# Re-ordering the tail of the second attention layer: spare PSUM banks and SBUF for the last row transposes, and filler matmuls on TensorE

A Trainium2 kernel in raw Bass, reviewed for correctness before it was run.

## The reference

~~~python
import numpy as np
import jax
import jax.numpy as jnp
def _softmax(x, axis=-1):
    return jax.nn.softmax(x, axis=axis)
def _gelu(x):
    return jax.nn.gelu(x, approximate=True)
def _silu(x):
    return jax.nn.silu(x)
def _sigmoid(x):
    return jax.nn.sigmoid(x)
def _layernorm(x, axis=-1, eps=1e-05):
    m = jnp.mean(x, axis=axis, keepdims=True)
    v = jnp.var(x, axis=axis, keepdims=True)
    return (x - m) / jnp.sqrt(v + eps)
def _scatter_add(tgt, idx, src, axis=0):
    return tgt.at[idx].add(src)
def _segment_sum(src, seg, n):
    return jax.ops.segment_sum(src, seg, n)
kernel_name = 'mk_hybrid_d1_jaxref_r4_4eb8dd'
def setup_inputs(seed: int=0):
    np.random.seed(seed)
    _w = jnp.asarray
    def _L0_attn_a_setup():
        import jax, jax.numpy as jnp
        import numpy as np
        import math
        NUM_HEADS = 16
        D_MODEL = 256
        B, T = (1, 1024)
        key = jax.random.key(seed)
        kx, kq, kk, kv, ko = jax.random.split(key, 5)
        s = 1.0 / math.sqrt(D_MODEL)
        return {'x': jax.random.normal(kx, (B, T, D_MODEL), dtype=jnp.float32), 'Wq': jax.random.normal(kq, (D_MODEL, D_MODEL), dtype=jnp.float32) * s, 'Wk': jax.random.normal(kk, (D_MODEL, D_MODEL), dtype=jnp.float32) * s, 'Wv': jax.random.normal(kv, (D_MODEL, D_MODEL), dtype=jnp.float32) * s, 'Wo': jax.random.normal(ko, (D_MODEL, D_MODEL), dtype=jnp.float32) * s}
    _L0_attn_a_in = _L0_attn_a_setup()
    def _L0_attn_b_setup():
        import jax, jax.numpy as jnp
        import numpy as np
        DIM = 256
        B, S = (8, 512)
        LN_EPS = 1e-05
        key = jax.random.key(seed)
        k1, k2, k3 = jax.random.split(key, 3)
        x = jax.random.normal(k1, (B, S, DIM), dtype=jnp.float32)
        w_qkv = jax.random.normal(k2, (3 * DIM, DIM), dtype=jnp.float32) * np.sqrt(2.0 / (DIM + 3 * DIM))
        w_fc = jax.random.normal(k3, (DIM, DIM), dtype=jnp.float32) * np.sqrt(2.0 / (DIM + DIM))
        b_fc = jnp.zeros((DIM,), dtype=jnp.float32)
        gamma = jnp.ones((DIM,), dtype=jnp.float32)
        beta = jnp.zeros((DIM,), dtype=jnp.float32)
        return {'x': x, 'w_qkv': w_qkv, 'w_fc': w_fc, 'b_fc': b_fc, 'gamma': gamma, 'beta': beta}
    _L0_attn_b_in = _L0_attn_b_setup()
    def _L0_ffn_setup():
        import jax, jax.numpy as jnp
        import numpy as np
        B, S, D = (1, 512, 256)
        I = 512
        E = 8
        K = 2
        LIMIT = 7.0
        ALPHA = 1.702
        EPS = 1e-05
        def _swiglu(h):
            x_glu = jnp.minimum(h[..., ::2], LIMIT)
            x_lin = jnp.clip(h[..., 1::2], -LIMIT, LIMIT)
            return x_glu * jax.nn.sigmoid(ALPHA * x_glu) * (x_lin + 1.0)
        def _moe(t, gate_w, gate_b, mlp1_w, mlp1_b, mlp2_w, mlp2_b):
            T = t.shape[0]
            logits = t @ gate_w + gate_b
            top_v, top_i = jax.lax.top_k(logits, K)
            probs = jax.nn.softmax(top_v, axis=-1)
            w = jnp.zeros((T, E), t.dtype).at[jnp.arange(T)[:, None], top_i].set(probs)
            def body(acc, ew):
                w1, b1, w2, b2, we = ew
                h = _swiglu(t @ w1 + b1)
                y = h @ w2 + b2
                return (acc + we[:, None] * y, None)
            acc0 = jnp.zeros((T, t.shape[1]), t.dtype)
            acc, _ = jax.lax.scan(body, acc0, (mlp1_w, mlp1_b, mlp2_w, mlp2_b, w.T))
            return acc
        key = jax.random.key(seed)
        ks = jax.random.split(key, 4)
        s = 0.02
        return {'x': jax.random.normal(ks[0], (B, S, D), jnp.float32), 'norm_scale': jnp.ones((D,), jnp.float32), 'gate_w': jax.random.normal(ks[1], (D, E), jnp.float32) * s, 'gate_b': jnp.zeros((E,), jnp.float32), 'mlp1_w': jax.random.normal(ks[2], (E, D, 2 * I), jnp.float32) * s, 'mlp1_b': jnp.zeros((E, 2 * I), jnp.float32), 'mlp2_w': jax.random.normal(ks[3], (E, I, D), jnp.float32) * s, 'mlp2_b': jnp.zeros((E, D), jnp.float32)}
    _L0_ffn_in = _L0_ffn_setup()
    _d = {'L0_attn_a_x': _L0_attn_a_in['x'], 'L0_attn_a_Wq': _L0_attn_a_in['Wq'], 'L0_attn_a_Wk': _L0_attn_a_in['Wk'], 'L0_attn_a_Wv': _L0_attn_a_in['Wv'], 'L0_attn_a_Wo': _L0_attn_a_in['Wo'], 'L0_attn_b_w_qkv': _L0_attn_b_in['w_qkv'], 'L0_attn_b_w_fc': _L0_attn_b_in['w_fc'], 'L0_attn_b_b_fc': _L0_attn_b_in['b_fc'], 'L0_attn_b_gamma': _L0_attn_b_in['gamma'], 'L0_attn_b_beta': _L0_attn_b_in['beta'], 'L0_ffn_norm_scale': _L0_ffn_in['norm_scale'], 'L0_ffn_gate_w': _L0_ffn_in['gate_w'], 'L0_ffn_gate_b': _L0_ffn_in['gate_b'], 'L0_ffn_mlp1_w': _L0_ffn_in['mlp1_w'], 'L0_ffn_mlp1_b': _L0_ffn_in['mlp1_b'], 'L0_ffn_mlp2_w': _L0_ffn_in['mlp2_w'], 'L0_ffn_mlp2_b': _L0_ffn_in['mlp2_b']}
    _x0 = _d['L0_attn_a_x']
    _d['L0_attn_a_x'] = jax.random.normal(jax.random.fold_in(jax.random.key(seed), 1), (4, 1024, 256), dtype=_x0.dtype)
    del _x0
    return _d
def reference(L0_attn_a_x, L0_attn_a_Wq, L0_attn_a_Wk, L0_attn_a_Wv, L0_attn_a_Wo, L0_attn_b_w_qkv, L0_attn_b_w_fc, L0_attn_b_b_fc, L0_attn_b_gamma, L0_attn_b_beta, L0_ffn_norm_scale, L0_ffn_gate_w, L0_ffn_gate_b, L0_ffn_mlp1_w, L0_ffn_mlp1_b, L0_ffn_mlp2_w, L0_ffn_mlp2_b):
    def _L0_attn_a_ref(x, Wq, Wk, Wv, Wo):
        import jax, jax.numpy as jnp
        import numpy as np
        import math
        NUM_HEADS = 16
        D_MODEL = 256
        B, T = (1, 1024)
        Bx, Tx, D = x.shape
        H = NUM_HEADS
        dk = D // H
        q = (x @ Wq.T).reshape(Bx, Tx, H, dk)
        k = (x @ Wk.T).reshape(Bx, Tx, H, dk)
        v = (x @ Wv.T).reshape(Bx, Tx, H, dk)
        scores = jnp.einsum('bthd,bshd->bhts', q, k) / math.sqrt(dk)
        causal_mask = jnp.triu(jnp.ones((Tx, Tx), dtype=bool), k=1)
        scores = jnp.where(causal_mask, jnp.float32(-jnp.inf), scores).astype(jnp.float32)
        attn = jax.nn.softmax(scores, axis=-1)
        out = jnp.einsum('bhts,bshd->bthd', attn, v).reshape(Bx, Tx, D)
        return out @ Wo.T
    def _L0_attn_b_ref(x, w_qkv, w_fc, b_fc, gamma, beta):
        import jax, jax.numpy as jnp
        import numpy as np
        DIM = 256
        B, S = (8, 512)
        LN_EPS = 1e-05
        scaling = DIM ** (-0.5)
        qkv = jnp.einsum('bsd,ed->bse', x, w_qkv)
        q, k, v = jnp.split(qkv, 3, axis=-1)
        att = jax.nn.softmax(jnp.einsum('bqd,bkd->bqk', q, k) * scaling, axis=-1)
        y = jnp.einsum('bqk,bvd->bqd', att, v)
        y = jnp.einsum('bqd,ed->bqe', y, w_fc) + b_fc
        h = x + y
        mu = jnp.mean(h, axis=-1, keepdims=True)
        var = jnp.var(h, axis=-1, keepdims=True)
        return (h - mu) * jax.lax.rsqrt(var + LN_EPS) * gamma + beta
    def _L0_ffn_ref(x, norm_scale, gate_w, gate_b, mlp1_w, mlp1_b, mlp2_w, mlp2_b):
        import jax, jax.numpy as jnp
        import numpy as np
        B, S, D = (1, 512, 256)
        I = 512
        E = 8
        K = 2
        LIMIT = 7.0
        ALPHA = 1.702
        EPS = 1e-05
        def _swiglu(h):
            x_glu = jnp.minimum(h[..., ::2], LIMIT)
            x_lin = jnp.clip(h[..., 1::2], -LIMIT, LIMIT)
            return x_glu * jax.nn.sigmoid(ALPHA * x_glu) * (x_lin + 1.0)
        def _moe(t, gate_w, gate_b, mlp1_w, mlp1_b, mlp2_w, mlp2_b):
            T = t.shape[0]
            logits = t @ gate_w + gate_b
            top_v, top_i = jax.lax.top_k(logits, K)
            probs = jax.nn.softmax(top_v, axis=-1)
            w = jnp.zeros((T, E), t.dtype).at[jnp.arange(T)[:, None], top_i].set(probs)
            def body(acc, ew):
                w1, b1, w2, b2, we = ew
                h = _swiglu(t @ w1 + b1)
                y = h @ w2 + b2
                return (acc + we[:, None] * y, None)
            acc0 = jnp.zeros((T, t.shape[1]), t.dtype)
            acc, _ = jax.lax.scan(body, acc0, (mlp1_w, mlp1_b, mlp2_w, mlp2_b, w.T))
            return acc
        Bx, Sx, Dx = x.shape
        ms = jnp.mean(x * x, axis=-1, keepdims=True)
        t = (x * jax.lax.rsqrt(ms + EPS) * norm_scale).reshape(Bx * Sx, Dx)
        y = _moe(t, gate_w, gate_b, mlp1_w, mlp1_b, mlp2_w, mlp2_b)
        return x + y.reshape(Bx, Sx, Dx)
    x = L0_attn_a_x
    x = x + _L0_attn_a_ref(_layernorm(x, axis=-1), L0_attn_a_Wq, L0_attn_a_Wk, L0_attn_a_Wv, L0_attn_a_Wo)
    x = x + _L0_ffn_ref(_layernorm(x, axis=-1), L0_ffn_norm_scale, L0_ffn_gate_w, L0_ffn_gate_b, L0_ffn_mlp1_w, L0_ffn_mlp1_b, L0_ffn_mlp2_w, L0_ffn_mlp2_b)
    x = x + _L0_attn_b_ref(_layernorm(x, axis=-1), L0_attn_b_w_qkv, L0_attn_b_w_fc, L0_attn_b_b_fc, L0_attn_b_gamma, L0_attn_b_beta)
    x = x + _L0_ffn_ref(_layernorm(x, axis=-1), L0_ffn_norm_scale, L0_ffn_gate_w, L0_ffn_gate_b, L0_ffn_mlp1_w, L0_ffn_mlp1_b, L0_ffn_mlp2_w, L0_ffn_mlp2_b)
    return x
_drawn_inputs = setup_inputs
def setup_inputs(seed=0):
    import zlib
    import numpy as np
    out = dict(_drawn_inputs(seed))
    spreads = {'L0_attn_b_b_fc': (0.0, 0.8),
     'L0_attn_b_gamma': (1.0, 0.2),
     'L0_attn_b_beta': (0.0, 0.1),
     'L0_ffn_norm_scale': (1.0, 0.6),
     'L0_ffn_gate_b': (0.0, 0.1),
     'L0_ffn_mlp1_b': (0.0, 0.1),
     'L0_ffn_mlp2_b': (0.0, 0.1)}
    factors = {}
    for name, (base, spread) in spreads.items():
        noise = np.random.default_rng([zlib.crc32(name.encode()), seed]).standard_normal(out[name].shape)
        drawn = base * np.exp(spread * noise) if base else spread * noise
        out[name] = jnp.asarray(drawn.astype(out[name].dtype))
    for name, factor in factors.items():
        out[name] = (out[name] * factor).astype(out[name].dtype)
    return out
~~~

## The kernel before

This version passed the check below.

Parts that the change does not touch are left out, as marked.

~~~python
from contextlib import ExitStack
import concourse.bass as bass
from concourse import mybir
F32 = mybir.dt.float32
BF16 = mybir.dt.bfloat16
I32 = mybir.dt.int32
I16 = mybir.dt.int16
ALU = mybir.AluOpType
ACT = mybir.ActivationFunctionType
AX = mybir.AxisListType
P = 128
B, S, D = 4, 1024, 256
T = B * S
NT = T // P
KD = D // P
EPS = 1e-5
H, DK = 16, 16
HG = 4
U = B * H // HG
QB = S // P
PAD = 32
ROUND = 1.5 * 2 ** 23
NEG = -1e30
Q_PART = (0, 0, 0, 1, 1, 2)
K_PART = (0, 1, 2, 0, 1, 0)
Q_RUNS = ((0, 0, 3), (3, 1, 2), (5, 2, 1))
ROWS = len(Q_PART) * DK
MROWS = 3
LOADS = 16 * 2 * len(Q_RUNS)
E, I = 8, 512
KI = I // P
LIMIT, ALPHA = 7.0, 1.702
MT = 2 * T // P + E - 1
SLOTS = MT * P
# ... lines 35 to 55 left out
class Mem:
    def __init__(self, nc, ctx, tag="", spent=None, whole=None):
        self.nc, self.ctx, self.tag, self.spent, self.whole = nc, ctx, tag, spent, whole
    def sb(self, name, shape, dt=F32):
        return self.ctx.enter_context(self.nc.sbuf_tensor(self.tag + name, shape, dt))
    def ps(self, name, shape, dt=F32):
        return self.ctx.enter_context(self.nc.psum_tensor(self.tag + name, shape, dt))
    def sem(self, name):
        s = self.ctx.enter_context(self.nc.semaphore(self.tag + name))
# ... lines 65 to 68 left out
    def pool_dma_sem(self, name):
        return self.whole.enter_context(self.nc.semaphore(self.tag + name))
# ... lines 71 to 78 left out
WARM = 14
def project_qkv(nc, mem, g, x_dram, qk_dram):
    CH = T // 512
# ... lines 82 to 118 left out
    with nc.Block(no_gpsimd_drain=True) as block:
# ... lines 120 to 167 left out
        def _(act):
            def root(c, s):
                act.wait_ge(mv_done, c + 1)
                act.activation(std[:, s, :], mv[:, s, :, 1], ACT.Sqrt, bias=g["eps"][:, :]).then_inc(std_done, 1)
            def heads_of(c):
                u, runs = {2: (0, Q_RUNS[:1]), 3: (0, Q_RUNS[1:]), 5: (1, Q_RUNS[:1]), 6: (1, Q_RUNS[1:2]), 7: (1, Q_RUNS[2:])}[c]
# ... lines 174 to 180 left out
            def turned(c, s):
                act.wait_ge(t_done, c + 1)
                act.copy(nT[:, s, 1, :], p_t[:, 1, :]).then_inc(nT1_done, 1)
            load_half(act, 1, x_in[0])
            act.wait_ge(g["eps_done"], 1)
            act.activation(trial[:, :], g["eps"][:, :], ACT.Sqrt).then_inc(tried, 1)
            act.wait_ge(mv_front, 1)
            act.activation(std[:, 0, 0:2], mv[:, 0, 0:2, 1], ACT.Sqrt, bias=g["eps"][:, :]).then_inc(std_front, 1)
            act.wait_ge(mv_done, 1)
            act.activation(std[:, 0, 2:4], mv[:, 0, 2:4, 1], ACT.Sqrt, bias=g["eps"][:, :]).then_inc(std_done, 1)
            turned(0, 0)
            def step(c, s, first, last):
# ... lines 193 to 211 left out
        def _(dve):
# ... lines 213 to 256 left out
            def turned(c, s):
                dve.wait_ge(t_done, c + 1)
                dve.tensor_copy(nT[:, s, 0, :], p_t[:, 0, :]).then_inc(nT0_done, 1)
            turned(0, 0)
            def step(c, s, first, last):
# ... lines 262 to 347 left out
MT_ITEM = 2
RING = 3
LAST_RING = 2 * RING
UNIT_ORDER = ("sqsqssqsq6qsqsqsqsqssqsqsqssqqsqsqsq0qsq"
              "sqsqsqsqssqssqqsqsqsqsq2qqsqsqssqqssqq4q"
              "ssq")
LAST_ORDER = "s" * 6 + "6" + "s" * 16 + "0" + "s" * 11 + "2" + "s" * 6 + "4"
# ... lines 355 to 383 left out
def attend_a(nc, mem, g, qk_dram, o_dram):
    items = sn_items()
    NI = len(items)
    AHEAD = 10
    steps = st_steps()
    NS = len(steps)
# ... lines 390 to 395 left out
    OT = [mem.sb("OT", [P, 512])[:, :], g["xs"][:, :, :].rearrange("p s d -> p (s d)")]
# ... lines 397 to 424 left out
    with nc.Block(no_gpsimd_drain=True) as block:
# ... lines 426 to 479 left out
        def _(act):
            def copy_out(u, c):
                act.wait_ge(pv_done, QB * u + (4 if c == 0 else QB))
                if not (isinstance(u, int) and u == 0):
                    act.wait_ge(o_out[c], 16 * u)
# ... lines 485 to 489 left out
            def step(u, s):
                first = is_first(u)
                for i, (kb, h, n, a, b) in enumerate(steps):
# ... lines 493 to 495 left out
                    act.activation(weights(kb, slice(h, h + n), a, b),
                                   key_scores(u, i)[:, 0:n * (b - a)].rearrange("p (n w) -> p n w", n=n),
                                   ACT.Exp, scale=DK ** -0.5).then_inc(exp_done, 1)
                    if i == ends[1] - 2 and not first:
                        copy_out(u - 1, 1)
# ... lines 501 to 621 left out
GROUP = 4
HELD = NT - 5
def out_rows(nc, mem, g, o_dram, t_dram, acc):
    C = DK + 1
    DEEP = 3
# ... lines 627 to 651 left out
    T_GROUPS = 6
# ... lines 653 to 656 left out
    STEPS = NT + 10
    def n_of(j):
        return g["R"][:, j % 8, :]
    def t_of(j):
        return g["R"][:, 8 + j % (T_GROUPS * GROUP), :]
    def x_of(j):
        return g["X"][:, j, :]
    def turned_rows_of(q):
# ... lines 665 to 671 left out
    with nc.Block(no_gpsimd_drain=True) as block:
        @block.sync
        def _(sp):
# ... lines 675 to 698 left out
            load(1)
            sp.dma_start(srep[:, :], g["scale"].partition_broadcast(P)).then_inc(c_in, 16)
            sp.dma_start(gw[:, :, :], g["gate_w"].rearrange("(k p) e -> p k e", p=P)).then_inc(c_in, 16)
            sp.dma_start(g["gb"][:, :], g["gate_b"].partition_broadcast(P)).then_inc(c_in, 16)
# ... lines 703 to 712 left out
        def _(pe):
# ... lines 714 to 738 left out
            def turn(j):
                pe.wait_ge(t_done, j + 1)
                if j >= 2:
                    pe.wait_ge(tT_done, j - 1)
                for k in range(KD):
                    mm = pe.transpose(p_t[:, j % 2, k * P:(k + 1) * P], t_of(j)[:, k * P:(k + 1) * P], g["ident"][:, :])
                mm.then_inc(tp_done, 1)
            def logits(j):
                if j < NT - 2:
                    pe.wait_ge(tT_done, j + 1)
                else:
                    pe.wait_ge(tT_last, j - (NT - 2) + 1)
# ... lines 751 to 768 left out
        def _(act):
# ... lines 770 to 774 left out
            def deviations(c):
                at = slice(GROUP * c, GROUP * (c + 1))
                act.wait_ge(mv_done, c + 1)
                act.activation(root[:, 0, at], g["mv"][:, at, 1], ACT.Sqrt, bias=g["eps"][:, :]).then_inc(root_done, 1)
                act.activation(root[:, 1, at], g["mv"][:, at, 1], ACT.Sqrt, bias=g["eps2"][:, :], scale=1.0 + EPS
                               ).then_inc(root_done, 1)
# ... lines 781 to 787 left out
            def turned(j):
                act.wait_ge(tp_done, j + 1)
                if j >= 2:
                    act.wait_ge(l_done, j - 1)
                act.copy(tT[:, j % 2, :], p_t[:, j % 2, 0:D]).then_inc(tT_done, 1)
            load_sums(act, 0)
            load_values(act, 0, (3,))
# ... lines 795 to 804 left out
        def _(dve):
# ... lines 806 to 819 left out
            def add(j):
                dve.wait_ge(px_done, j + 1)
                dve.tensor_tensor(x_of(j), p_x[:, j % 2, 0:D], x_of(j), ALU.add).then_inc(x_done, 1)
            def statistics(j):
                dve.wait_ge(x_done, j + 1)
# ... lines 825 to 832 left out
            def coefficients(c):
# ... lines 834 to 839 left out
                dve.tensor_tensor(inv[:, 1, at], inv[:, 1, at], root[:, 0, at], ALU.mult).then_inc(coef_done, 1)
            def scaled(j):
                dve.wait_ge(n_done, j + 1)
                if j == 0:
# ... lines 844 to 849 left out
            def add_normal(j):
                dve.tensor_tensor(x_of(j), x_of(j), n_of(j), ALU.add).then_inc(added_last, 1)
            for j in range(STEPS):
                if j < NT:
# ... lines 854 to 867 left out
            for j in (NT - 2, NT - 1):
                dve.wait_ge(tp_done, j + 1)
                dve.wait_ge(l_done, j - 1)
                dve.tensor_copy(tT[:, j % 2, :], p_t[:, j % 2, 0:D]).then_inc(tT_last, 1)
        @block.gpsimd
        def _(pool):
            for j in range(HELD):
                pool.wait_ge(n_done, j + 1)
                pool.tensor_tensor(x_of(j), x_of(j), n_of(j), ALU.add).then_inc(added, 1)
def rank(nc, mem, g, t_dram, w_dram):
    Q = 2 * NT
    QQ = 16
    BOUNDS = (0, 8, 24, 40, 56, 64)
    GROUPS = len(BOUNDS) - 1
    L = mem.sb("L", [P, NT, E])
# ... lines 883 to 917 left out
    with nc.Block(no_gpsimd_drain=True) as block:
# ... lines 919 to 931 left out
        def _(act):
            act.wait_ge(diff_done, 1)
            act.activation(diff[:, 1, :], diff[:, 0, :], ACT.Exp).then_inc(exp_done, 1)
            act.wait_ge(wt_done, 1)
            act.copy(wT[:, :], p_w[0:Q, 0:P]).then_inc(wT_done, 1)
            act.wait_ge(slots_done, 1)
            for k in range(GROUPS):
# ... lines 939 to 1098 left out
def experts(nc, mem, g, t_dram, w_dram, acc, spent, ahead):
# ... lines 1100 to 1122 left out
    with nc.Block(no_gpsimd_drain=True) as block:
# ... lines 1124 to 1154 left out
        def _(pe):
            pe.wait_ge(g["w_in"], 16 * (U + NT // 2))
            def rows(j, s, first):
                pe.wait_ge(xs_in[s], 8 * (j - s) + 16)
                if not first:
                    pe.wait_ge(tT_done, j)
                for k in range(KD):
                    mm = pe.transpose(p_t[:, k * P:(k + 1) * P], xs[:, s, k * P:(k + 1) * P], g["ident"][:, :])
# ... lines 1163 to 1186 left out
            def step(j, s, first, last):
                begins = first and s == 0
                if not begins:
                    e = expert_of(j - 1)
                pe.wait_ge(tT_done, j + 1)
                if not last and not begins:
                    rows(j + 1, 1 - s, False)
# ... lines 1194 to 1204 left out
        def _(act):
            def rows(j, s, first):
                act.wait_ge(tp_done, j + 1)
                if not first:
                    act.wait_ge(l_done, j - 1)
                act.copy(tT[:, s, :], p_t[:, 0:D]).then_inc(tT_done, 1)
            def copy_weights(j, s, first):
                e = act.value_load(g["expert"][0:1, bass.ds(j, 1)], min_val=0, max_val=E - 1)
# ... lines 1213 to 1218 left out
            def result(j, s, first):
                act.wait_ge(yb_done, j + 1)
                act.wait_ge(g["wt_in"][s], 8 * (j - s) + 16)
                if not (isinstance(j, int) and j < 2):
                    act.wait_ge(y_out, 16 * (j - 1))
                act.activation(y[:, s, :], yb[:, s, :], ACT.Copy, scale=wt[:, bass.ds(j, 1)]).then_inc(y_done, 1)
            rows(0, 0, True)
            def step(j, s, first, last):
# ... lines 1227 to 1232 left out
                if not first:
                    act.wait_ge(hid_done, j - 1)
                act.activation(sig[:, s, :], glu[:, s, :], ACT.Sigmoid, scale=ALPHA).then_inc(sig_done, 1)
            in_turn(act, step, 2)
            result(MT - 2, 1, False)
            result(MT - 1, 0, False)
        @block.vector
        def _(dve):
# ... lines 1241 to 1251 left out
            def step(j, s, first, last):
                e = dve.value_load(g["expert"][0:1, bass.ds(j, 1)], min_val=0, max_val=E - 1)
                def columns(t):
                    return t[:, s, :].rearrange("p (c n) -> p c n", c=KI)
                def bias(half):
                    return g["b1"][:, bass.ds(e, 1), half * KI:(half + 1) * KI].rearrange("p e c -> p (e c)").unsqueeze(2
                        ).to_broadcast([P, KI, P])
                dve.wait_ge(g_done, j + 1)
                dve.tensor_tensor(columns(glu), columns(p_g), bias(0), ALU.add).then_inc(g_read, 1)
                dve.wait_ge(g_read, j + 1)
                dve.tensor_scalar(glu[:, s, :], glu[:, s, :], LIMIT, None, ALU.min).then_inc(glu_done, 1)
                if last:
                    result(j - 1, 1 - s, expert_of(j - 1), False)
                dve.wait_ge(l_done, j + 1)
                dve.tensor_tensor(columns(lin), columns(p_l), bias(1), ALU.add).then_inc(l_read, 1)
                dve.wait_ge(l_read, j + 1)
                dve.tensor_scalar(lin[:, s, :], lin[:, s, :], LIMIT, -LIMIT, ALU.min, ALU.max).then_inc(lin_done, 1)
# ... lines 1269 to 1281 left out
def layer_b(nc, mem, g, acc_in, t_dram, acc):
    SCALE = D ** -0.5
# ... lines 1284 to 1307 left out
    IT = 8
    HIDDEN = ({1: (0, 1), 2: (2, 3, 4), 3: (5, 6, 7)}, {1: (0, 1, 2, 3), 2: (4, 5, 6, 7)})
    RESIDUAL = ({2: (0, 1), 3: (2, 3, 4), 4: (5, 6, 7)}, {2: (0, 1, 2), 3: (3, 4, 5), 4: (6, 7)})
    SCALED = ({6: (0, 1), 7: (2, 3)}, {6: (0, 1)})
    c_in, = (mem.sem(s) for s in ("c_in",))
    x_in = [mem.sem(f"x_in{c}") for c in range(NT // 4)]
    ww_done, ww_read, w_done, wa_read, wd_read = (mem.sem(s) for s in ("ww_d", "ww_r", "w_d", "wa_r", "wd_r"))
    st_done, mv_done, root_done, inv_done, coef_done = (
        [mem.sem(f"{s}{i}") for i in range(3)] for s in ("st_d", "mv_d", "root_d", "inv_d", "coef_d"))
    n_done, nb_done, xb_done, hn_done, hg_done, x2_done, n2_done, xn_done, t_done = (
        mem.sem(s) for s in ("n_d", "nb_d", "xb_d", "hn_d", "hg_d", "x2_d", "n2_d", "xn_d", "t_d"))
    ns_done, pv_done, vs_done = (mem.sem(s) for s in ("ns_d", "pv_d", "vs_d"))
    s_done, m_done, e_done, rec_done, mul_done, h_done = (
        mem.sem(s) for s in ("s_d", "m_d", "e_d", "rec_d", "mul_d", "h_d"))
    tp_done, tT_done, l_done = (mem.sem(s) for s in ("tp_d", "tT_d", "l_d"))
    t_out = [mem.pool_dma_sem(f"t_out{s}") for s in range(2)]
    x_out = mem.pool_dma_sem("x_out")
    g["rows_out"] = [(t_out[s], 16 * (NT // 8)) for s in range(2)]
    g["sums_out"] = x_out, 16 * (NT // 4 + 1)
    def n_of(j):
        return g["R"][:, j % 16, :]
    def h_of(j):
        return g["R"][:, 16 + j % 16, :]
    def x_of(j):
        return g["X"][:, j, :]
    def turned_in(p):
        k = p - (NT - QB) // 2
        return p_t[:, :] if k < 0 else p_s[:, k // 2, k % 2, :]
    def turned_to(p):
        k = p - (NT - QB) // 2
        return g["xs"][:, :, :].rearrange("p s d -> p (s d)") if k < 0 else gT[:, k // 2, k % 2 * 512:(k % 2 + 1) * 512]
    def unit(i, b):
        if i == 0:
            return slice(4 * b, 4 * b + 4) if b < 2 else slice(QB * (b - 1), QB * b)
        if b < B - 1:
            return slice(QB * b, QB * (b + 1))
        at = QB * (B - 1) + QB // 2 * (b - B + 1)
        return slice(at, at + QB // 2)
    def unit_of(j):
        return j // QB if j < NT - QB // 2 else B
    def first_unit_of(j):
        return j // 4 if j < QB else j // QB + 1
    def t_of(j):
        return h_of(j) if j < NT // 2 else n_of(j)
    def t_at(c):
        return 16 + 4 * c if 4 * c < NT // 2 else 4 * c % 16
    with nc.Block(no_gpsimd_drain=True) as block:
        @block.sync
        def _(sp):
            def load(c):
                sp.dma_start(g["X"][:, 4 * c:4 * c + 4, :],
                             acc_in[4 * c * P:4 * (c + 1) * P, :].rearrange("(t p) d -> p t d", p=P)
# ... lines 1360 to 1362 left out
            for c in range(2, 4):
                load(c)
            sp.dma_start(bias[:, :], g["b_fc"].partition_broadcast(P)).then_inc(c_in, 16)
            sp.dma_start(bet[:, :], g["beta"].partition_broadcast(P)).then_inc(c_in, 16)
            sp.dma_start(gam[:, :], g["gamma"].partition_broadcast(P)).then_inc(c_in, 16)
            sp.dma_start(srep[:, :], g["scale"].partition_broadcast(P)).then_inc(c_in, 16)
            sp.dma_start(gw[:, :, :], g["gate_w"].rearrange("(k p) e -> p k e", p=P)).then_inc(c_in, 16)
            for c in range(4, NT // 4):
# ... lines 1371 to 1373 left out
            for c in range(NT // 4):
# ... lines 1375 to 1380 left out
                elif c == NT // 4 - 2:
                    sp.wait_ge(x_lifted, 4)
                else:
                    sp.wait_ge(x_last, 1)
# ... lines 1385 to 1389 left out
        def _(pool):
            def add_bias(j):
                pool.wait_ge(w_done, IT * (j // QB) + 4)
                pool.tensor_tensor(n_of(j), n_of(j), bias[:, :], ALU.add).then_inc(nb_done, 1)
            def add_beta(j):
                pool.wait_ge(n_done, j + 1)
                pool.tensor_tensor(x_of(j), x_of(j), bet[:, :], ALU.add).then_inc(xb_done, 1)
            def times_gamma(j):
                pool.wait_ge(hn_done, j + 1)
                pool.tensor_tensor(h_of(j), h_of(j), gam[:, :], ALU.mult).then_inc(hg_done, 1)
            def add_normal(j):
                pool.wait_ge(n2_done, j + 1)
                pool.tensor_tensor(x_of(j), x_of(j), h_of(j), ALU.add).then_inc(xn_done, 1)
            pool.wait_ge(c_in, 80)
            for q in range(QB):
# ... lines 1405 to 1426 left out
        def _(act):
            def deviations(i, b):
                act.wait_ge(mv_done[i], b + 1)
                at = unit(i, b)
                var = g[("mv", "mv2", "mv")[i]][:, at, 1]
                act.activation(root[:, i, at], var, ACT.Sqrt, bias=g["eps"][:, :]).then_inc(root_done[i], 1)
                if i == 2:
                    act.activation(root[:, 3, at], var, ACT.Sqrt, bias=g["eps2"][:, :], scale=1.0 + EPS
# ... lines 1435 to 1441 left out
            def turned(b, i):
                half, k = i // 2, i % 2
                act.wait_ge(w_done, IT * b + i + 1)
                if b >= 2:
                    act.wait_ge(s_done, QB * (b - 1))
                act.activation(nT[:, b % 2, k, half * 512:(half + 1) * 512], p_w[:, i % 2, :], ACT.Copy,
                               accum_out=nsum[:, b % 2, k, half:half + 1]).then_inc(wa_read, 1)
            def keys(b, i):
                half = (i - 4) // 2
                act.wait_ge(w_done, IT * b + i + 1)
                if b >= 1:
                    act.wait_ge(s_done, QB * (b - 1) + 4 * half + 4)
                act.copy(gT[:, 0, half * 512:(half + 1) * 512], p_w[:, 0, :]).then_inc(wa_read, 1)
            def exponential(j):
                s = j % 2
                act.wait_ge(m_done, j + 1)
                if j >= 2:
                    act.wait_ge(mul_done, j - 1)
                scores = p_s[:, s].rearrange("p a b -> p (a b)")
                act.activation(scores, scores, ACT.Exp, bias=small[:, s, 0:1], accum_out=small[:, s, 2:3]
                               ).then_inc(e_done, 1)
            def hidden_normal(j):
                act.wait_ge(coef_done[1], unit_of(j) + 1)
                act.activation(h_of(j), h_of(j), ACT.Identity, scale=inv[:, 1, j:j + 1], bias=shift[:, 1, j:j + 1]
                               ).then_inc(hn_done, 1)
            def second_normal(j):
                act.wait_ge(coef_done[2], 2 * (unit_of(j) + 1))
                act.activation(h_of(j), x_of(j), ACT.Identity, scale=inv[:, 2, j:j + 1],
                               bias=shift[:, 2, j:j + 1]).then_inc(n2_done, 1)
            def turned_rows(p):
                act.wait_ge(tp_done, p + 1)
                if 1 <= p < (NT - QB) // 2:
                    act.wait_ge(l_done, p)
                act.copy(turned_to(p), turned_in(p)).then_inc(tT_done, 1)
            act.activation(table[:, :], g["eps"][:, :], ACT.Sqrt)
            for i, w in enumerate((Mw, Nw)):
                for k in range(KD):
                    act.wait_ge(ww_done, 2 * i + k + 1)
                    act.activation(w[:, k, :], p_w[:, k, 0:D], ACT.Copy, scale=SCALE if i == 0 else 1.0
                                   ).then_inc(ww_read, 1)
            for half in range(2):
                deviations(0, half)
                for q in range(4):
                    normal(4 * half + q)
            for i in range(4):
                turned(0, i)
            keys(0, 4)
            keys(0, 6)
            for b in range(B):
                last, back, front = QB * (b - 2), QB * (b - 1), QB * (b + 1)
                for q in range(QB):
                    exponential(QB * b + q)
                    if q == 0:
                        if b >= 1:
                            keys(b, 6)
                        if b + 1 < B:
                            deviations(0, b + 2)
                    if q < 3 and b >= 2:
                        turned_rows(last // 2 + q + 1)
                    if q == 0 and b >= 1:
                        deviations(1, b - 1)
# ... lines 1503 to 1511 left out
                    if b >= 1:
                        early = 0 if b < B - 1 else 1
                        if q in HIDDEN[early]:
                            for i in HIDDEN[early][q]:
                                hidden_normal(back + i)
                        if q == 5 - early:
                            deviations(2, b - 1)
                        if 6 - early <= q < 8 - early:
                            for i in range(4):
                                second_normal(back + 4 * (q - 6 + early) + i)
                        if q == 7 and b < B - 1:
                            turned_rows(back // 2)
            last, back = QB * (B - 2), QB * (B - 1)
            deviations(1, B - 1)
            turned_rows(last // 2)
            deviations(1, B)
            for i in range(4):
                hidden_normal(back + i)
            turned_rows(last // 2 + 1)
            for i in range(4, QB):
                hidden_normal(back + i)
            turned_rows(last // 2 + 2)
            deviations(2, B - 1)
            for i in range(4):
                second_normal(back + i)
            turned_rows(last // 2 + 3)
            act.wait_ge(lift_done, 1)
            for i in range(4):
                act.activation(x_of(back + i), x_of(back + i), ACT.Identity, scale=lift[:, i:i + 1],
                               bias=shift[:, 2, back + i:back + i + 1]).then_inc(x_lifted, 1)
            turned_rows(back // 2)
            deviations(2, B)
            second_normal(back + 4)
            second_normal(back + 5)
            turned_rows(back // 2 + 1)
            second_normal(back + 6)
            second_normal(back + 7)
            turned_rows(back // 2 + 2)
            turned_rows(back // 2 + 3)
        @block.vector
        def _(dve):
            def statistics(i, j, row, done):
                ins = dve.bn_stats(g["st6"][:, j, :], row)
                if j == unit(i, (first_unit_of(j), unit_of(j), unit_of(j))[i]).stop - 1:
                    ins.then_inc(done, 1)
            def first_statistics(j):
                dve.wait_ge(x_in[j // 4], 16)
                statistics(0, j, x_of(j), st_done[0])
            def moments(i, b):
                dve.wait_ge(st_done[i], b + 1)
                at = unit(i, b)
                for j in range(at.start, at.stop):
                    ins = dve.bn_aggr(g[("mv", "mv2", "mv")[i]][:, j, :], g["st6"][:, j, :])
                ins.then_inc(mv_done[i], 1)
            def coefficients(i, b):
                at = unit(i, b)
                if i < 2:
                    dve.wait_ge(root_done[i], b + 1)
                    dve.reciprocal(inv[:, i, at], root[:, i, at]).then_inc(inv_done[i], 1)
                else:
                    dve.wait_ge(root_done[2], 2 * b + 2)
                    dve.reciprocal(inv[:, 2:4, at], root[:, 2:4, at]).then_inc(inv_done[2], 1)
                dve.wait_ge(inv_done[i], b + 1)
                if i == 2:
                    dve.tensor_tensor(inv[:, 3, at], inv[:, 3, at], root[:, 2, at], ALU.mult).then_inc(coef_done[2], 1)
                dve.scalar_tensor_tensor(out=shift[:, i, at], in0=g[("mv", "mv2", "mv")[i]][:, at, 0], scalar=-1.0,
                                         in1=inv[:, i, at], op0=ALU.mult, op1=ALU.mult).then_inc(coef_done[i], 1)
            def column_sums(b):
# ... lines 1580 to 1584 left out
            def keys(b, i):
                half = (i - 4) // 2
                dve.wait_ge(w_done, IT * b + i + 1)
                if b >= 1:
                    dve.wait_ge(s_done, QB * (b - 1) + 4 * half + 4)
                dve.tensor_copy(gT[:, 1, half * 512:(half + 1) * 512], p_w[:, 1, :]).then_inc(wd_read, 1)
            def value_sum(b):
                dve.wait_ge(pv_done, b + 1)
                dve.tensor_copy(vsum[:, b % 2, :], p_v).then_inc(vs_done, 1)
            def maximum(j):
                s = j % 2
                dve.wait_ge(s_done, j + 1)
                dve.tensor_reduce(small[:, s, 0:1], p_s[:, s], AX.XY, ALU.max, negate=True).then_inc(m_done, 1)
            def inverse_sum(j):
                s = j % 2
# ... lines 1600 to 1615 left out
            def attended_statistics(j):
                dve.wait_ge(h_done, j + 1)
                statistics(1, j, h_of(j), st_done[1])
            def residual(j):
                dve.wait_ge(hg_done, j + 1)
                dve.wait_ge(xb_done, j + 1)
                dve.tensor_tensor(x_of(j), h_of(j), x_of(j), ALU.add).then_inc(x2_done, 1)
            def residual_statistics(j):
                dve.wait_ge(x2_done, j + 1)
                statistics(2, j, x_of(j), st_done[2])
            def scaled(j):
                dve.wait_ge(n2_done, j + 1)
                if j < NT // 2:
# ... lines 1629 to 1644 left out
            for b in range(B):
                last, back, front = QB * (b - 2), QB * (b - 1), QB * (b + 1)
                for q in range(QB):
# ... lines 1648 to 1684 left out
                    if b >= 1:
                        if q == 0:
                            moments(1, b - 1)
                        if q == 0 and b >= 2:
                            for i in range(4, QB):
                                scaled(last + i)
                        if q == 4 and not early:
                            moments(2, b - 1)
                        if q == 5:
                            coefficients(2, b - 1)
                            if early:
                                moments(1, b)
                        for i in SCALED[early].get(q, ()):
                            scaled(back + i)
            last, back = QB * (B - 2), QB * (B - 1)
            inverse_sum(NT - 1)
            weight_sum(NT - 1)
            attended(NT - 1)
            attended_statistics(NT - 1)
            moments(1, B)
            coefficients(1, B - 1)
            scaled(last + 2)
            coefficients(1, B)
            for i in range(3, 6):
                scaled(last + i)
            for i in range(4):
                residual(back + i)
                if i:
                    residual_statistics(back + i - 1)
            residual_statistics(back + 3)
            moments(2, B - 1)
            scaled(last + 6)
            scaled(last + 7)
            residual(back + 4)
            coefficients(2, B - 1)
            dve.tensor_scalar(lift[:, :], inv[:, 2, unit(2, B - 1)], 1.0, None, ALU.add).then_inc(lift_done, 1)
            residual_statistics(back + 4)
            residual(back + 5)
            scaled(back)
            residual_statistics(back + 5)
            residual(back + 6)
            scaled(back + 1)
            residual_statistics(back + 6)
            residual(back + 7)
            scaled(back + 2)
            residual_statistics(back + 7)
            moments(2, B)
            scaled(back + 3)
            coefficients(2, B)
            for i in range(4, QB):
                scaled(back + i)
            rows = slice(NT - QB // 2, NT)
            dve.tensor_tensor(g["X"][:, rows, :], g["X"][:, rows, :], g["R"][:, rows, :], ALU.add).then_inc(x_last, 1)
        @block.tensor
        def _(pe):
            def wait_read(b, i):
                if i in (5, 7):
                    pe.wait_ge(wd_read, 2 * b + (1 if i == 5 else 2))
                else:
                    pe.wait_ge(wa_read, 6 * b + (i + 1 if i < 5 else 6))
            def free(b, i):
                if i >= 2:
                    wait_read(b, i - 2)
                elif b >= 1:
                    wait_read(b - 1, IT - 2 + i)
            def turn(b, i):
# ... lines 1751 to 1765 left out
            def value_sum(b):
                pe.wait_ge(ns_done, b + 1)
                if b >= 1:
                    pe.wait_ge(vs_done, b)
                if b >= 3:
                    pe.wait_ge(tT_done, QB // 2 * (b - 2))
                for k in range(KD):
                    mm = pe.matmul(p_v, nsum_rep[:, k, :], Nw[:, k, :], start=(k == 0), stop=(k == KD - 1),
                                   skip_group_check=True)
                mm.then_inc(pv_done, 1)
            def scores(j):
                b, q = j // QB, j % QB
                if q % 4 == 0:
                    wait_read(b, 4 + q // 2)
                    wait_read(b, 5 + q // 2)
                if j >= 2:
                    pe.wait_ge(e_done, j - 1)
                for half in range(2):
                    for k in range(KD):
                        mm = pe.matmul(p_s[:, j % 2, half, :], gT[:, k, q * P:(q + 1) * P],
                                       nT[:, b % 2, k, half * 512:(half + 1) * 512], start=(k == 0), stop=(k == KD - 1))
                mm.then_inc(s_done, 1)
            def turn_rows(j):
                p = j // 2
                if p >= (NT - QB) // 2:
                    pe.wait_ge(e_done, NT)
                elif p >= 1:
                    pe.wait_ge(tT_done, p)
                pe.wait_ge(vs_done, min(j // QB + 3, B))
                for i in range(2):
                    pe.wait_ge(t_done, j + i + 1)
                    for k in range(KD):
                        mm = pe.transpose(turned_in(p)[:, (2 * i + k) * P:(2 * i + k + 1) * P],
                                          t_of(j + i)[:, k * P:(k + 1) * P], g["ident"][:, :])
                mm.then_inc(tp_done, 1)
            def logits(j):
                p = j // 2
                pe.wait_ge(tT_done, p + 1)
                for i in range(2):
                    for k in range(KD):
                        mm = pe.matmul(p_l[:, E * (j + i):E * (j + i + 1)],
                                       turned_to(p)[:, (2 * i + k) * P:(2 * i + k + 1) * P], gw[:, k, :],
                                       start=(k == 0), stop=(k == KD - 1), skip_group_check=True)
                mm.then_inc(l_done, 1)
            pe.wait_ge(g["wb_in"], 64)
            for i in range(2):
                if i:
                    pe.wait_ge(ww_read, 2)
                for k in range(KD):
                    for e in range(KD):
                        lhs = wn[e][:, 2 * i, k * P:(k + 1) * P]
                        rhs = wn[e][:, 1, :] if i == 0 else wfT[:, e, :]
                        mm = pe.matmul(p_w[:, k, 0:D], lhs, rhs, start=(e == 0), stop=(e == KD - 1))
                    mm.then_inc(ww_done, 1)
            pe.wait_ge(ww_read, 4)
            for i in range(4):
                turn(0, i)
            for i in range(4, IT):
                keys(0, i)
            value_sum(0)
            pe.wait_ge(c_in, 80)
            for b in range(B):
                last, back = QB * (b - 2), QB * (b - 1)
                for q in range(QB):
                    scores(QB * b + q)
                    if b >= 2 and q < 4:
                        logits(last + 2 * q)
                        if q < 3:
                            turn_rows(last + 2 * q + 2)
                    if b + 1 < B:
                        if q == 2 or q == 3:
                            turn(b + 1, 2 * q - 4)
                            turn(b + 1, 2 * q - 3)
                        if q >= 4:
                            keys(b + 1, q)
                        if q == 5:
                            value_sum(b + 1)
                    if 1 <= b < B - 1 and q == 7:
                        turn_rows(back)
            last, back = QB * (B - 2), QB * (B - 1)
            for i in range(0, QB, 2):
                if i:
                    logits(last + i - 2)
                turn_rows(last + i)
            logits(last + QB - 2)
            for i in range(0, QB, 2):
                turn_rows(back + i)
                if i:
                    logits(back + i - 2)
            logits(NT - 2)
def constants(mem, g):
    g["ident"] = mem.sb("ident", [P, P])
    g["identb"] = mem.sb("identb", [P, P], BF16)
    g["maskb"] = mem.sb("maskb", [P, P], BF16)
    g["beforem"] = mem.sb("beforem", [P, P], BF16)
    g["onesb"] = mem.sb("onesb", [P, P], BF16)
    g["minusb"] = mem.sb("minusb", [P, P], BF16)
    g["ones"] = mem.sb("ones", [P, E * NT])
    g["eps"] = mem.sb("eps", [P, 1])
    g["eps2"] = mem.sb("eps2", [P, 1])
    g["rev"] = mem.sb("rev", [P, E], BF16)
    g["ramp"] = mem.sb("ramp", [P, P], BF16)
    g["code"] = mem.sb("code", [P, 2 * NT], I16)
    g["marks"] = g["code"][:, :].bitcast(BF16)
    g["spare"] = mem.sb("spare", [P, MT])
    g["set_done"], g["ident_done"], g["eps_done"] = (mem.sem(s) for s in ("set_done", "ident_done", "eps_done"))
def first_constants(pool, g):
    done = 0
    def made(ins):
        nonlocal done
        done += 1
        ins.then_inc(g["set_done"], 1)
    made(pool.memset(g["ident"][:, :], 0.0))
    pool.memset(g["eps"][:, :], EPS).then_inc(g["eps_done"], 1)
    made(pool.memset(g["identb"][:, :], 0.0))
# ... lines 1881 to 1900 left out
def program(nc, a, out):
    g = dict(a)
    qk_dram = nc.dram_tensor("qk_parts", [2, U, 3 * DK, HG, S], BF16).ap()
    o_dram = nc.dram_tensor("o_rows", [U, P, S], F32).ap()
    t_dram = nc.dram_tensor("t_rows", [T, D], F32).ap()
    w_dram = nc.dram_tensor("pick_weights", [2 * T, 1], F32).ap()
    x_dram = nc.dram_tensor("x_rows", [T + P, D], F32).ap()
# ... lines 1908 to 1976 left out
def kernel(**inputs):
# ... lines 1978 to 1981 left out
    aps = {k: nc.dram_tensor(f"in_{k}", a.shape, mybir.dt.from_np(a.dtype), kind="ExternalInput").ap()
           for k, a in arrays.items()}
    out = nc.dram_tensor("out", (T + P, D), F32, kind="ExternalOutput").ap()
# ... lines 1985 to 1988 left out
~~~

## The change

The tail of `layer_b` is shortened by letting the last transposes of blocks 16 to 23 overlap instead of taking turns on one PSUM bank and one SBUF buffer. Pairs 9 and 11 go through `p_w[:, 0, :]`, and pairs 9 to 11 are copied into the half of `nT` that block 3 no longer needs, guarded by the completion of block 2's scores. ScalarE and VectorE work is re-ordered so that the row copies come before the lifted sums. Matmuls whose results nobody reads keep TensorE busy between the real ones.

~~~diff
--- before.py
+++ after.py
@@ -1331,12 +1331,18 @@
     def x_of(j):
         return g["X"][:, j, :]
     def turned_in(p):
         k = p - (NT - QB) // 2
-        return p_t[:, :] if k < 0 else p_s[:, k // 2, k % 2, :]
+        if k < 0:
+            return p_w[:, 0, :] if k in (-3, -1) else p_t[:, :]
+        return p_s[:, k // 2, k % 2, :]
     def turned_to(p):
         k = p - (NT - QB) // 2
-        return g["xs"][:, :, :].rearrange("p s d -> p (s d)") if k < 0 else gT[:, k // 2, k % 2 * 512:(k % 2 + 1) * 512]
+        if k < -3:
+            return g["xs"][:, :, :].rearrange("p s d -> p (s d)")
+        if k < 0:
+            return nT[:, 0, (k + 3) // 2, (k + 3) % 2 * 512:((k + 3) % 2 + 1) * 512]
+        return gT[:, k // 2, k % 2 * 512:(k % 2 + 1) * 512]
     def unit(i, b):
         if i == 0:
             return slice(4 * b, 4 * b + 4) if b < 2 else slice(QB * (b - 1), QB * b)
         if b < B - 1:
@@ -1469,10 +1475,12 @@
                 act.activation(h_of(j), x_of(j), ACT.Identity, scale=inv[:, 2, j:j + 1],
                                bias=shift[:, 2, j:j + 1]).then_inc(n2_done, 1)
             def turned_rows(p):
                 act.wait_ge(tp_done, p + 1)
-                if 1 <= p < (NT - QB) // 2:
+                if 1 <= p < (NT - QB) // 2 - 3:
                     act.wait_ge(l_done, p)
+                elif p < (NT - QB) // 2:
+                    act.wait_ge(s_done, NT - QB)
                 act.copy(turned_to(p), turned_in(p)).then_inc(tT_done, 1)
             act.activation(table[:, :], g["eps"][:, :], ACT.Sqrt)
             for i, w in enumerate((Mw, Nw)):
                 for k in range(KD):
@@ -1531,15 +1539,11 @@
             for i in range(4, QB):
                 hidden_normal(back + i)
             turned_rows(last // 2 + 2)
             deviations(2, B - 1)
+            turned_rows(last // 2 + 3)
             for i in range(4):
                 second_normal(back + i)
-            turned_rows(last // 2 + 3)
-            act.wait_ge(lift_done, 1)
-            for i in range(4):
-                act.activation(x_of(back + i), x_of(back + i), ACT.Identity, scale=lift[:, i:i + 1],
-                               bias=shift[:, 2, back + i:back + i + 1]).then_inc(x_lifted, 1)
             turned_rows(back // 2)
             deviations(2, B)
             second_normal(back + 4)
             second_normal(back + 5)
@@ -1547,8 +1551,12 @@
             second_normal(back + 6)
             second_normal(back + 7)
             turned_rows(back // 2 + 2)
             turned_rows(back // 2 + 3)
+            act.wait_ge(lift_done, 1)
+            for i in range(4):
+                act.activation(x_of(back + i), x_of(back + i), ACT.Identity, scale=lift[:, i:i + 1],
+                               bias=shift[:, 2, back + i:back + i + 1]).then_inc(x_lifted, 1)
         @block.vector
         def _(dve):
             def statistics(i, j, row, done):
                 ins = dve.bn_stats(g["st6"][:, j, :], row)
@@ -1708,19 +1716,20 @@
             for i in range(3, 6):
                 scaled(last + i)
             for i in range(4):
                 residual(back + i)
+                if i == 1:
+                    scaled(last + 6)
+                    scaled(last + 7)
                 if i:
                     residual_statistics(back + i - 1)
             residual_statistics(back + 3)
             moments(2, B - 1)
-            scaled(last + 6)
-            scaled(last + 7)
             residual(back + 4)
+            residual_statistics(back + 4)
             coefficients(2, B - 1)
+            residual(back + 5)
             dve.tensor_scalar(lift[:, :], inv[:, 2, unit(2, B - 1)], 1.0, None, ALU.add).then_inc(lift_done, 1)
-            residual_statistics(back + 4)
-            residual(back + 5)
             scaled(back)
             residual_statistics(back + 5)
             residual(back + 6)
             scaled(back + 1)
@@ -1786,11 +1795,14 @@
                                        nT[:, b % 2, k, half * 512:(half + 1) * 512], start=(k == 0), stop=(k == KD - 1))
                 mm.then_inc(s_done, 1)
             def turn_rows(j):
                 p = j // 2
-                if p >= (NT - QB) // 2:
+                k = p - (NT - QB) // 2
+                if k >= 0:
                     pe.wait_ge(e_done, NT)
-                elif p >= 1:
+                elif k >= -2:
+                    pe.wait_ge(tT_done, p - 1)
+                elif k < -3 and p >= 1:
                     pe.wait_ge(tT_done, p)
                 pe.wait_ge(vs_done, min(j // QB + 3, B))
                 for i in range(2):
                     pe.wait_ge(t_done, j + i + 1)
@@ -1806,8 +1818,11 @@
                         mm = pe.matmul(p_l[:, E * (j + i):E * (j + i + 1)],
                                        turned_to(p)[:, (2 * i + k) * P:(2 * i + k + 1) * P], gw[:, k, :],
                                        start=(k == 0), stop=(k == KD - 1), skip_group_check=True)
                 mm.then_inc(l_done, 1)
+            def unread(n):
+                for _ in range(n):
+                    pe.matmul(p_w[:, 1, 0:E * NT], g["ident"][:, :], g["ones"][:, :], start=True, stop=True)
             pe.wait_ge(g["wb_in"], 64)
             for i in range(2):
                 if i:
                     pe.wait_ge(ww_read, 2)
@@ -1842,18 +1857,33 @@
                             value_sum(b + 1)
                     if 1 <= b < B - 1 and q == 7:
                         turn_rows(back)
             last, back = QB * (B - 2), QB * (B - 1)
-            for i in range(0, QB, 2):
-                if i:
-                    logits(last + i - 2)
-                turn_rows(last + i)
-            logits(last + QB - 2)
-            for i in range(0, QB, 2):
-                turn_rows(back + i)
-                if i:
-                    logits(back + i - 2)
-            logits(NT - 2)
+            turn_rows(last)
+            unread(8)
+            logits(last)
+            unread(2)
+            turn_rows(last + 2)
+            turn_rows(last + 4)
+            unread(1)
+            logits(last + 2)
+            unread(1)
+            logits(last + 4)
+            unread(2)
+            turn_rows(last + 6)
+            unread(1)
+            logits(last + 6)
+            unread(1)
+            turn_rows(back)
+            unread(1)
+            logits(back)
+            turn_rows(back + 2)
+            unread(3)
+            turn_rows(back + 4)
+            logits(back + 2)
+            turn_rows(back + 6)
+            logits(back + 4)
+            logits(back + 6)
 def constants(mem, g):
     g["ident"] = mem.sb("ident", [P, P])
     g["identb"] = mem.sb("identb", [P, P], BF16)
     g["maskb"] = mem.sb("maskb", [P, P], BF16)
~~~

## The check

The check is the build for the chip, then a run in the instruction-level simulator with its race detector on. The run must end, and the outputs must be finite and agree with the reference within bounds. The ways it can end:

A. it passes
B. a data race: two accesses to the same memory (SBUF, PSUM or DRAM) that nothing orders, a PSUM bank conflict among them
C. a semaphore race: a wait that different increments can meet, or an increment or clear that is not ordered with a wait and can change what the wait sees
D. deadlock or hang: instructions wait on each other for ever, whether the build finds the cycle, the simulator stops, or the run times out
E. NaN or inf turns up in an output or on the way
F. wrong values: finite, but they differ from the reference by more than the check allows
G. a read of memory that was never written or still holds another tile's data, or an access out of bounds
H. the build refuses the kernel: no space, an operand or instruction that the hardware rules do not allow, or a check of the builder such as low-precision accumulation
I. the chip stops the program with an error

## The review, before the run

Numbers: `NT` = 32, `QB` = 8, `B` = 4, so `(NT - QB) // 2` = 12. Pairs p run from 0 to 15. In the tail, `last` = 16 and `back` = 24.

**PSUM for pairs 8 to 11.** Pairs 8 and 10 use `p_t`; pairs 9 and 11 use `p_w[:, 0, :]`.
- Pair 10 waits `tT_done` >= 9, so pair 8 has been copied out.
- Pair 11 waits `tT_done` >= 10, so pair 9 has been copied out.
- Pair 9 has no wait. `scores(28)` has already called `wait_read(3, 6)` and `wait_read(3, 7)`, so `p_w` has been read. Safe.

**`unread`.** It writes 256 fp32 columns of `p_w[:, 1]`, whose last reader is covered by the same waits. Operands are `ident` [128,128] and `ones` [128,256], both F32. Nothing reads the result. Safe.

**SBUF for pairs 9 to 11.** The target is `nT[:, 0]`, last read by the scores of block 2. Block 3 lives in `nT[:, 1]`. `s_done` rises once per `scores(j)`, so 24 covers j = 0..23. That guard is right for these three pairs. `xs` at pair 8 still waits `l_done` >= 8. Pairs 12 and up keep `gT` and `e_done` >= 32.

**VectorE and ScalarE order in the tail.** `scaled(22)` and `scaled(23)` now follow `residual(25)`, which depends on earlier hidden normals. ScalarE's `turned_rows(11)` needs `t_done` >= 24, which those supply. `lift_done` is produced without waiting on ScalarE's later rows. No cycle found there.

**Guards in `turned_rows`, over every p.** This deserves the least trust. The old code was `if 1 <= p < (NT - QB) // 2`, with no else, so p = 0 waited only on `tp_done`. The new code is:
- `if 1 <= p < (NT - QB) // 2 - 3`, which takes p = 1..8;
- `elif p < (NT - QB) // 2`, which takes p = 9, 10, 11 **and p = 0**.

So pair 0 now runs `act.wait_ge(s_done, NT - QB)`, that is, `s_done` >= 24.

Pair 0 is reached in the main loop through `if q == 7 and b < B - 1: turned_rows(back // 2)` at b = 1, where `back` = 0. At that point ScalarE has issued `exponential(15)`, and `exponential(16)` comes later in its stream.

TensorE has issued `turn_rows(0)` after `scores(15)`. The transpose itself has no new wait, so `tp_done` reaches 1. TensorE then enters b = 2 and can issue at most `scores(16)`, giving `s_done` <= 17. Next comes `logits(last + 2 * q)` = `logits(0)`, which waits `tT_done` >= 1. That increment belongs to the copy ScalarE is holding back.

Even without `logits(0)`, `scores(18)` needs `e_done` >= 17, hence `exponential(16)`, which is behind the same wait. ScalarE waits for TensorE and TensorE for ScalarE. VectorE runs out at `maximum` for want of `s_done`, and GpSimd follows. No other engine increments `s_done` or `tT_done`, so nothing can break the cycle.

This happens long before the re-ordered tail. Any race or bank conflict there would not be reached in simulation. Up to b = 1, q = 7 the order of instructions is unchanged from the version that passed, so an earlier race is unlikely. No new operand looks illegal at build. Values are never compared.

Chances: A 2%, B 1%, C 1%, D 94%, E 0%, F 1%, G 0%, H 1%, I 0%.

Forecast: D

## The result

The version deadlocked.

~~~text
DeadlockException: Deadlock detected!
simulate(): machine quiescent with 41 timeline(s) still parked — deadlock:
  core 0 I-13361: parked on SemWait { wait: SyncWait { sync_type: semaphore, id: 119, ant_name: Some("b_t_d"), wait_mode: sem_ge_imm, wait_value: Some(12), wait_reg: None }, receive_overhead_ns: 0 }
  core 0 I-13508: parked on SemWait { wait: SyncWait { sync_type: semaphore, id: 124, ant_name: Some("b_hn_d"), wait_mode: sem_ge_imm, wait_value: Some(9), wait_reg: None }, receive_overhead_ns: 35 }
  core 0 I-13510: parked on DeviceAcquire { device: Engine { engine: Pool, component: WAIT_STAGE }, role: OTHER, parts: DeviceParts { mask: 65535, mode: 0 } }
  core 0 I-13512: parked on DeviceAcquire { device: Engine { engine: Pool, component: WAIT_STAGE }, role: OTHER, parts: DeviceParts { mask: 65535, mode: 0 } }
  core 0 I-13514: parked on DeviceAcquire { device: Engine { engine: Pool, component: WAIT_STAGE }, role: OTHER, parts: DeviceParts { mask: 65535, mode: 0 } }
  core 0 I-13516: parked on DeviceAcquire { device: Engine { engine: Pool, component: WAIT_STAGE }, role: OTHER, parts: DeviceParts { mask: 65535, mode: 0 } }
  core 0 I-13518: parked on DeviceAcquire { device: Engine { engine: Pool, component: WAIT_STAGE }, role: OTHER, parts: DeviceParts { mask: 65535, mode: 0 } }
  core 0 I-13520: parked on DeviceAcquire { device: Engine { engine: Pool, component: WAIT_STAGE }, role: OTHER, parts: DeviceParts { mask: 65535, mode: 0 } }
  core 0 I-13522: parked on DeviceAcquire { device: Engine { engine: Pool, component: WAIT_STAGE }, role: OTHER, parts: DeviceParts { mask: 65535, mode: 0 } }
  core 0 I-13524: parked on DeviceAcquire { device: Engine { engine: Pool, component: WAIT_STAGE }, role: OTHER, parts: DeviceParts { mask: 65535, mode: 0 } }
  core 0 I-13532: parked on DeviceAcquire { device: Engine { engine: Pool, component: ISSUE_QUEUE }, role: OTHER, parts: DeviceParts { mask: 65535, mode: 0 } }
  core 0 I-13828: parked on SemWait { wait: SyncWait { sync_type: semaphore, id: 160, ant_name: Some("b_s_d"), wait_mode: sem_ge_imm, wait_value: Some(24), wait_reg: None }, receive_overhead_ns: 8 }
  core 0 I-13830: parked on DeviceAcquire { device: Engine { engine: Activation, component: WAIT_STAGE }, role: OTHER, parts: DeviceParts { mask: 65535, mode: 0 } }
  core 0 I-14531: parked on SemWait { wait: SyncWait { sync_type: semaphore, id: 160, ant_name: Some("b_s_d"), wait_mode: sem_ge_imm, wait_value: Some(18), wait_reg: None }, receive_overhead_ns: 7 }
  core 0 I-14533
~~~

## The repair

A later version passed the same check. Against the failing version:

~~~diff
--- before.py
+++ after.py
@@ -1472,19 +1472,19 @@
                                ).then_inc(hn_done, 1)
             def second_normal(j):
                 act.wait_ge(coef_done[2], 2 * (unit_of(j) + 1))
                 act.activation(h_of(j), x_of(j), ACT.Identity, scale=inv[:, 2, j:j + 1],
                                bias=shift[:, 2, j:j + 1]).then_inc(n2_done, 1)
             def turned_rows(p):
                 act.wait_ge(tp_done, p + 1)
                 if 1 <= p < (NT - QB) // 2 - 3:
                     act.wait_ge(l_done, p)
-                elif p < (NT - QB) // 2:
+                elif 1 <= p < (NT - QB) // 2:
                     act.wait_ge(s_done, NT - QB)
                 act.copy(turned_to(p), turned_in(p)).then_inc(tT_done, 1)
             act.activation(table[:, :], g["eps"][:, :], ACT.Sqrt)
             for i, w in enumerate((Mw, Nw)):
                 for k in range(KD):
                     act.wait_ge(ww_done, 2 * i + k + 1)
                     act.activation(w[:, k, :], p_w[:, k, 0:D], ACT.Copy, scale=SCALE if i == 0 else 1.0
                                    ).then_inc(ww_read, 1)
             for half in range(2):
~~~

## Why

**The fault.** The lines are in ScalarE's `turned_rows`:

`if 1 <= p < (NT - QB) // 2 - 3:`
`elif p < (NT - QB) // 2:`
`act.wait_ge(s_done, NT - QB)`

With `NT` = 32 and `QB` = 8, the first test takes p = 1 to 8. The second was written for p = 9 to 11, whose copies now go into `nT[:, 0]`. It has no lower bound, so it also takes p = 0. Before the change there was one test, `if 1 <= p < (NT - QB) // 2:`, which pair 0 did not meet, so it waited on `tp_done` alone. Now it also waits for `s_done` >= 24.

**The waits in code order.**
- ScalarE, b = 1, q = 7: it passes `exponential(15)`, then reaches `turned_rows(back // 2)` with `back` = 0, so `turned_rows(0)`. It parks on `s_done` >= 24. The copy that would bring `tT_done` to 1 is behind that wait, and so is `exponential(16)`.
- TensorE, b = 1, q = 7: `scores(15)`, then `turn_rows(0)`, which needs nothing from that copy. Then b = 2, q = 0: `scores(16)`, the 17th increment of `s_done`. Next in its stream is `logits(0)`, which waits for `tT_done` >= 1.

ScalarE holds the increment TensorE needs. TensorE has yet to issue `scores(17)` to `scores(23)`, which ScalarE needs. In the shown code of `layer_b`, `scores` is the only place that increments `s_done`, and `turned_rows` the only one for `tT_done`.

**The message.** The wait on `b_s_d` for 24 is ScalarE's, and the next entry is stuck in Activation's wait stage behind it. The wait on `b_s_d` for 18 fits `maximum(17)` on VectorE, which says the count stood at 17, as counted above. The wait on `b_hn_d` for 9 is GpSimd's `times_gamma(8)`. It needs `hidden_normal(8)`, which ScalarE reaches only at b = 2, q = 1, and the other Pool entries queue behind it. The wait on `b_t_d` for 12 fits rows that cannot be finished before ScalarE goes on, but its engine is in lines left out. TensorE's own entry does not appear before the print is cut off, so its place at `logits(0)` comes from the code.

**The repair.** One line changes: `elif 1 <= p < (NT - QB) // 2:`. Pair 0 again meets no test, as in the version that passed. Pairs 9 to 11 keep their guard, and by then TensorE has issued the scores of block 2 in earlier code, so it can be met.

This cures the fault. Pair 0 goes to `xs`, not to `nT`, and no earlier pair has used `xs` in this routine, so the wait protected nothing there.

The rest of the change is untouched by the repair: the `p_w` and `nT` targets, the waits in `turn_rows`, the `unread` matmuls, and the new order on ScalarE and VectorE. The later version passed with all of it, so none of it caused this stop, and the simulator found no race in it. The evidence does not show whether the re-ordering made the kernel faster.

## On a chip

Yes, it would hang on a chip as well (not run): the cycle is in the kernel's own semaphore counts. The Trainium skill's page on PSUM says ScalarE's queue is strict FIFO, so the later `exponential(16)` could not pass the parked copy, and its page on debugging hangs lists an unsatisfiable set of semaphore waits among the causes of hangs.

## The review in hindsight

The forecast was right. The deciding step was to evaluate both tests for every p and to note that the second takes "p = 9, 10, 11 **and p = 0**". The review then looked up where pair 0 is called, at b = 1 and q = 7, and laid ScalarE's and TensorE's streams side by side. Its figure `s_done` <= 17 agrees with the message, where a wait for 18 is parked. Its remark that VectorE runs out at `maximum` fits the same entry.

One detail is loose. The review says that ScalarE's `turned_rows(11)` needs `t_done` >= 24. ScalarE waits there on `tp_done`; it is TensorE's `turn_rows(22)` that waits for `t_done` up to 24. The dependency is real but runs through TensorE, and the conclusion does not change.

## What to carry to other kernels

When a guarded range gains a second branch, list every index the new condition takes, including those that used to match no branch at all. Here p = 0 fell below the first range and into an `elif` written for p = 9 to 11. For each index that gains a wait, find its call in code order and check that the awaited count can be reached before anything that stands behind that wait. A change aimed at the code after a loop can stop the kernel inside the loop, here at the helper's first call, if it edits a helper that both share.
